# A change to a kernel

A Trainium2 kernel in raw Bass. Each change is traced through the code before it is run; then its result is given, and at the end why.

## The reference

~~~python
import numpy as np
import jax
import jax.numpy as jnp
def _softmax(x, axis=-1):
    return jax.nn.softmax(x, axis=axis)
def _gelu(x):
    return jax.nn.gelu(x, approximate=True)
def _silu(x):
    return jax.nn.silu(x)
def _sigmoid(x):
    return jax.nn.sigmoid(x)
def _layernorm(x, axis=-1, eps=1e-05):
    m = jnp.mean(x, axis=axis, keepdims=True)
    v = jnp.var(x, axis=axis, keepdims=True)
    return (x - m) / jnp.sqrt(v + eps)
def _scatter_add(tgt, idx, src, axis=0):
    return tgt.at[idx].add(src)
def _segment_sum(src, seg, n):
    return jax.ops.segment_sum(src, seg, n)
kernel_name = 'mk_rec_standalone_d1_rec_r8_7edb0b'
def setup_inputs(seed: int=0):
    np.random.seed(seed)
    _w = jnp.asarray
    def _rec_inputs():
        import jax
        import jax.numpy as jnp
        _rk = jax.random.key(seed)
        r_x = -0.000520686 + 1.00062 * jax.random.normal(jax.random.fold_in(_rk, 1), (512, 2, 1024), jnp.float32)
        return r_x
    r_x = _rec_inputs()
    def _L0_rec_setup():
        import jax, jax.numpy as jnp
        import numpy as np
        B, L, D, F = (1024, 2, 1024, 4096)
        key = jax.random.key(seed)
        k1, k2, k3 = jax.random.split(key, 3)
        scale = 1.0 / np.sqrt(D)
        x = jax.random.normal(k1, (B, L, D), dtype=jnp.float32)
        W_enc = jax.random.normal(k2, (L, D, F), dtype=jnp.float32) * scale
        b_enc = jnp.zeros((F,), dtype=jnp.float32)
        W_dec = jax.random.normal(k3, (L, F, D), dtype=jnp.float32) * scale
        b_dec = jnp.zeros((L, D), dtype=jnp.float32)
        return {'x': x, 'W_enc': W_enc, 'b_enc': b_enc, 'W_dec': W_dec, 'b_dec': b_dec}
    _L0_rec_all = _L0_rec_setup()
    _L0_rec_in = {k: v for k, v in _L0_rec_all.items() if k in ('W_enc', 'b_enc', 'W_dec', 'b_dec')}
    del _L0_rec_all
    return {'r_x': r_x, 'L0_rec_W_enc': _L0_rec_in['W_enc'], 'L0_rec_b_enc': _L0_rec_in['b_enc'], 'L0_rec_W_dec': _L0_rec_in['W_dec'], 'L0_rec_b_dec': _L0_rec_in['b_dec']}
def reference(r_x, L0_rec_W_enc, L0_rec_b_enc, L0_rec_W_dec, L0_rec_b_dec):
    import jax
    import jax.numpy as jnp
    def _L0_rec_ref(x, W_enc, b_enc, W_dec, b_dec):
        import jax, jax.numpy as jnp
        import numpy as np
        B, L, D, F = (1024, 2, 1024, 4096)
        f = jax.nn.relu(jnp.einsum('bld,ldf->bf', x, W_enc) + b_enc)
        x_hat = jnp.einsum('bf,lfd->bld', f, W_dec) + b_dec
        return x_hat
    y = _L0_rec_ref(r_x, L0_rec_W_enc, L0_rec_b_enc, L0_rec_W_dec, L0_rec_b_dec)
    return y
_drawn_inputs = setup_inputs
def setup_inputs(seed=0):
    import zlib
    import numpy as np
    out = dict(_drawn_inputs(seed))
    spreads = {'L0_rec_b_enc': (0.0, 0.1), 'L0_rec_b_dec': (0.0, 0.1)}
    factors = {}
    for name, (base, spread) in spreads.items():
        noise = np.random.default_rng([zlib.crc32(name.encode()), seed]).standard_normal(out[name].shape)
        drawn = base * np.exp(spread * noise) if base else spread * noise
        out[name] = jnp.asarray(drawn.astype(out[name].dtype))
    for name, factor in factors.items():
        out[name] = (out[name] * factor).astype(out[name].dtype)
    return out
~~~

## The kernel

This version passes the check below. Lines that stand in the diff are not repeated here, as marked.

~~~python
from contextlib import ExitStack
import concourse.bass as bass
from concourse import mybir
def autoencoder_kernel(nc, xT, w_enc, b_enc, w_dec, b_dec, outT):
    F32 = mybir.dt.float32
    F32R = mybir.dt.float32r
    ACT = mybir.ActivationFunctionType
    ALU = mybir.AluOpType
    P = 128
    K, B = xT.shape
    LAYERS, F, D = w_dec.shape
    HB = B // 2
    C = 512
    PAIRS = 8
    RAW = 4
    WARM = 12
    assert LAYERS == 2 and K == 2 * PAIRS * P and B == 512 and D == 2 * C and F == 8 * C
    RUNS = [("enc1", True, [0, 1, 2, 3], 0), ("enc2", False, [0, 1, 2, 3], 0), ("dec1", False, [0, 1], 0),
            ("dec2", True, [0, 1], 0), ("dec3", True, [1, 0], PAIRS), ("dec4", False, [1, 0], PAIRS)]
# ... lines 20 to 39 stand in the diff
             "dec4": [(False, 2), (False, 3), (False, 4)],
# ... lines 41 to 52 stand in the diff
    TILE_STEP = [1, 2, 3, 4, 5, 5, 6, 6]
# ... lines 54 to 60 stand in the diff
            FORMS_AT.setdefault(form_step(r, i), []).append((r, i))
    w_enc = w_enc.rearrange("l d f -> (l d) f").rearrange("(i p h) f -> i h p f", h=2, p=P)
    x_pairs = xT.rearrange("(i p h) b -> p i h b", h=2, p=P)
    with ExitStack() as ctx:
        def sbuf(name, shape, dt=F32):
            return ctx.enter_context(nc.sbuf_tensor(name, shape, dt))
        def sem(name):
            return ctx.enter_context(nc.semaphore(name))
        place = sbuf("place", [P, 76, HB])
        forms = sbuf("forms", [P, PAIRS, 2, 4, HB], F32R)
        w_raw = sbuf("w_raw", [P, RAW, 4 * C])
        w_split = sbuf("w_split", [P, 2, 2, 2, 2 * C], F32R)
        s_sum = sbuf("s_sum", [P, 2, HB])
        ident = sbuf("ident", [P, P])
        zeros = sbuf("zeros", [P, C], mybir.dt.bfloat16)
        b_enc_sb = sbuf("b_enc_sb", [P, F // P])
# ... lines 77 to 87 stand in the diff
        w_sums_done = sem("w_sums_done")
        hi_done = sem("hi_done")
        lo_done = sem("lo_done")
        form_begun = sem("form_begun")
        form_summed = sem("form_summed")
        form_hi = sem("form_hi")
        form_lo = sem("form_lo")
        multiplied = sem("multiplied")
        copied = sem("copied")
        summed = sem("summed")
        folded = sem("folded")
        transposed = sem("transposed")
        tile_out = sem("tile_out")
        tail_out = [sem("tail_out_act"), sem("tail_out_dve")]
        stored = sem("stored")
        T_PLACE = 72
        X_PLACE = [56, 60, 64, 68, 0, 4, T_PLACE, 48]
        X_AGAIN = 0
        def pair_place(r, i):
            if r < 2:
                return (X_AGAIN if r == 1 and i == PAIRS - 1 else X_PLACE[i]), 2
            q = i + RUNS[r][3]
            return (q // 4) * 16 + (q % 4) * 2, 8
        def whole(block):
            return place[:, block:block + 4, :].rearrange("p (m h) b -> p m (h b)", m=2)
        def out_place(n):
            _, kind, _, c, _ = CHUNKS[n]
            if kind in ("enc1", "enc2"):
                a, b = 8 * (1 + 2 * c), 8 * (2 + 2 * c)
                return a, b, a + 4, b + 4
            if c == 0:
                return 64, T_PLACE, 20, 68
# ... lines 120 to 125 stand in the diff
        def split(s, q, part):
            n = 2 if q == 0 or FOUR[s] else 1
            return w_split[:, s % 2, q, part, 0:n * C]
        def banks(p):
            return sums[:, 2 * p:2 * p + 2, :]
        def form_counts(r, i):
            return r * PAIRS + i + 1
        block = ctx.enter_context(nc.Block())
# ... lines 134 to 141 stand in the diff
                else:
                    row = (i // 4) * 8 * P + (i % 4) * P
                    top, low = w_dec[c, row:row + P, :], w_dec[c, row + 4 * P:row + 5 * P, :]
                if s >= RAW:
                    sp.wait_ge(lo_done, 2 * (s - RAW + 1))
                if four:
                    sp.dma_start(w_pos(s, 0, 2), top).then_inc(w_loaded[s % RAW], 16)
                    sp.dma_start(w_pos(s, 2, 2), low).then_inc(w_loaded[s % RAW], 16)
                else:
                    sp.dma_start(w_pos(s, 0), top[:, C:2 * C]).then_inc(w_loaded[s % RAW], 16)
                    sp.dma_start(w_pos(s, 1, 2), low).then_inc(w_loaded[s % RAW], 16)
            def load_x(i, block, loaded):
                sp.dma_start(whole(block), x_pairs[:, i, :, :]).then_inc(loaded, 16)
            def store(e):
                for t in range(8):
                    if e == 1:
                        sp.wait_ge(tile_out, 32 + t + 1)
                    else:
                        sp.wait_ge(tail_out[t % 2], t // 2 + 1)
# ... lines 161 to 183 stand in the diff
                    load_x(PAIRS - 1, X_AGAIN, x_loaded[PAIRS])
            store(1)
            store(0)
            sp.wait_ge(stored, 16 * 16)
        @block.gpsimd
        def _(pool):
            nc.gpsimd.memset(ident[:], 0.0).then_inc(ident_set, 1)
# ... lines 191 to 203 stand in the diff
                y11, y12, y21, y22 = out_place(n)
                pool.wait_ge(copied, COPIED[n + 1])
                fold(y11, U2)
                pool.wait_ge(summed, SUMMED[n + 1])
                fold(U3, V_PLACE)
                fold(y21, V_PLACE)
                pool.wait_ge(folded, FOLDED[n] + 48)
                fold(y12, U3)
                fold(y22, U3)
        @block.scalar
# ... lines 214 to 222 stand in the diff
                n = 2 if q == 0 or FOUR[s] else 1
                nc.scalar.copy(split(s, q, 0), w_pos(s, 2 * q, n)).then_inc(hi_done, 1)
            def form_his(r, i):
                at, kh = pair_place(r, i)
                if r < 2:
                    act.wait_ge(x_loaded[PAIRS if r == 1 and i == PAIRS - 1 else i], 16)
                else:
# ... lines 230 to 235 stand in the diff
                    act.wait_ge(form_summed, form_counts(r, i))
                    nc.scalar.copy(forms[:, i, 0, 1:4:2, :], s_sum[:]).then_inc(form_hi, 1)
                else:
                    nc.scalar.copy(forms[:, i, 0, 1, :], place[:, at + kh, :]).then_inc(form_hi, 1)
                    act.wait_ge(form_summed, form_counts(r, i))
                    nc.scalar.copy(forms[:, i, 0, 0:3:2, :], s_sum[:]).then_inc(form_hi, 1)
            def copy_out(n, k):
                kind = CHUNKS[n][1]
# ... lines 244 to 249 stand in the diff
                    dst, p = [(y22, 0), (y11, 1), (y12, 2)][k]
                    if n == 8:
                        act.wait_ge(transposed, 32)
                    else:
                        act.wait_ge(form_lo, form_counts(3, 3))
                else:
                    dst, p = [(U2, 0), (U3, 1)][k]
# ... lines 257 to 263 stand in the diff
            def tile(t):
                c, j = t // 8, t % 8
                act.wait_ge(transposed, t + 1)
                src = sums[:, 6 + t % 2, :]
                if c < 4:
                    if t == 0:
                        act.wait_ge(bias_loaded, 32)
                        act.wait_ge(form_lo, form_counts(1, PAIRS - 1))
                    at = 16 * c + 2 * j
                    col = c * 8 + j
                    nc.scalar.activation(place[:, at:at + 2, :], src, ACT.Relu,
                                         bias=b_enc_sb[:, col:col + 1]).then_inc(tile_out, 1)
                else:
                    if t == 32:
                        act.wait_ge(form_lo, form_counts(5, PAIRS - 1))
                    at = OUT_PLACE + 16 + 2 * j
# ... lines 280 to 304 stand in the diff
                for r, i in FORMS_AT.get(s, ()):
# ... lines 306 to 312 stand in the diff
                    tile(32 + j)
            for j in range(0, 8, 2):
                act.wait_ge(transposed, 40 + j + 1)
                at = OUT_PLACE + 2 * j
                nc.scalar.activation(place[:, at:at + 2, :], sums[:, TAIL_BANK[j], :], ACT.Identity,
                                     bias=b_dec_sb[:, j:j + 1]).then_inc(tail_out[0], 1)
        @block.vector
        def _(dve):
            def add(out, a, b, op=ALU.add):
# ... lines 322 to 339 stand in the diff
                n = 2 if q == 0 or FOUR[s] else 1
                add(split(s, q, 1), w_pos(s, 2 * q, n), split(s, q, 0).bitcast(F32),
                    ALU.subtract).then_inc(lo_done, 1)
            def form_sums(r, i):
                at, kh = pair_place(r, i)
                if r < 2:
                    dve.wait_ge(x_loaded[PAIRS if r == 1 and i == PAIRS - 1 else i], 16)
                else:
                    dve.wait_ge(tile_out, 16 if r < 4 else 32)
                if r or i:
                    dve.wait_ge(form_lo, form_counts(r, i) - 1)
                if RUNS[r][1]:
                    add(s_sum[:, 0, :], place[:, at + kh + 1, :], place[:, at + 1, :],
                        ALU.subtract).then_inc(form_begun, 1)
                    dve.wait_ge(form_begun, form_counts(r, i))
                    add(s_sum[:, 1, :], s_sum[:, 0, :], place[:, at, :]).then_inc(form_summed, 1)
                else:
                    add(s_sum[:], place[:, at:at + kh + 1:kh, :], place[:, at + 1:at + kh + 2:kh, :],
                        ALU.subtract).then_inc(form_begun, 1)
                    dve.wait_ge(form_begun, form_counts(r, i))
                    add(s_sum[:, 1, :], s_sum[:, 1, :], s_sum[:, 0, :],
                        ALU.subtract).then_inc(form_summed, 1)
            def form_lo_direct(r, i):
                at, kh = pair_place(r, i)
                dve.wait_ge(form_hi, 2 * form_counts(r, i) - 1)
                if RUNS[r][1]:
                    add(forms[:, i, 1, 0:3:2, :], place[:, at:at + kh + 2:kh + 1, :],
                        forms[:, i, 0, 0:3:2, :].bitcast(F32), ALU.subtract)
                else:
                    add(forms[:, i, 1, 1, :], place[:, at + kh, :],
                        forms[:, i, 0, 1, :].bitcast(F32), ALU.subtract)
            def form_lo_sums(r, i):
                dve.wait_ge(form_hi, 2 * form_counts(r, i))
                which = slice(1, 4, 2) if RUNS[r][1] else slice(0, 3, 2)
                dve.wait_ge(form_summed, form_counts(r, i))
                add(forms[:, i, 1, which, :], s_sum[:], forms[:, i, 0, which, :].bitcast(F32),
                    ALU.subtract).then_inc(form_lo, 1)
            def take_out(n, k):
# ... lines 378 to 384 stand in the diff
                    dve.wait_ge(summed, before)
                if kind == "enc1":
                    dve.wait_ge(copied, COPIED[n] + k)
                    if k == 1:
                        dve.wait_ge(multiplied, ready + 4)
                        op = add(y22, banks(3), y11, sub)
                    elif k == 2:
                        dve.wait_ge(summed, before + 1)
                        op = add(y12, y22, y12, sub)
                    else:
                        op = add(y21, y21, y22, sub)
                elif kind in ("enc2", "dec4"):
                    if n < len(CHUNKS) - 1:
# ... lines 398 to 407 stand in the diff
                        op = add(y21, banks(0), y21, sub)
                    elif k == 3:
                        op = add(y11, y11, banks(1))
                    else:
                        op = add(y12, y12, banks(2))
                else:
                    first = kind == "dec2" or n == UNBROKEN + 1
                    if k == 1:
                        dve.wait_ge(copied, COPIED[n])
                        dve.wait_ge(folded, FOLDED[n])
                        dve.wait_ge(multiplied, ready + 3)
                        op = add(y21, y22 if first else y21, banks(2), sub)
                    else:
                        dve.wait_ge(copied, COPIED[n + 1])
                        dve.wait_ge(multiplied, ready + 4)
# ... lines 423 to 452 stand in the diff
                        take_out(n - 1, m)
                if k == 1 and kind in ("dec2", "dec3"):
# ... lines 455 to 461 stand in the diff
                    lo(s, 0)
                if k == 1 and kind in ("dec2", "dec3"):
# ... lines 464 to 470 stand in the diff
                    form_lo_direct(r, i)
                    form_lo_sums(r, i)
                if k == 1 and kind == "enc1":
                    take_out(n - 1, 2)
                    take_out(n - 1, 3)
            def last_tile(j):
                dve.wait_ge(transposed, 40 + j + 1)
                at = OUT_PLACE + 2 * j
                nc.vector.tensor_scalar(place[:, at:at + 2, :], sums[:, TAIL_BANK[j], :],
                                        b_dec_sb[:, j:j + 1], None, ALU.add).then_inc(tail_out[1], 1)
            for m in range(1, 4):
                take_out(len(CHUNKS) - 1, m)
            last_tile(1)
            last_tile(3)
            take_out(len(CHUNKS) - 1, 4)
            last_tile(5)
# ... lines 487 to 509 stand in the diff
                            if copy:
                                pe.wait_ge(copied, COPIED[n - 1] + number)
                            else:
                                pe.wait_ge(summed, SUMMED[n - 1] + number)
# ... lines 514 to 529 stand in the diff
                for b in range(4):
                    at = (top if b < 2 else low) + (b % 2) * 2 + (j % 4) // 2
                    src = place[:, at, (j % 2) * P:(j % 2 + 1) * P]
                    last = nc.tensor.transpose(sums[:, bank, b * P:(b + 1) * P], src, ident[:])
                last.then_inc(transposed, 1)
            pe.wait_ge(zeros_set, 1)
# ... lines 536 to 543 stand in the diff
                    multiply(s + 1, [0])
                if n in TILED:
                    for j in range(8):
                        if TILE_STEP[j] == k:
                            t = TILED.index(n) * 8 + j
                            if t == 0:
                                pe.wait_ge(ident_set, 2)
                            if j == 0:
                                pe.wait_ge(summed, SUMMED[n])
                            if t >= 2:
                                pe.wait_ge(tile_out, t - 1)
                            transpose(n - 1, j, 6 + t % 2)
            n = len(CHUNKS) - 1
            multiply(STEPS - 2, [1])
            multiply(STEPS - 1, [1])
            multiply(STEPS - 2, [2])
            for j in range(8):
                if j == 4:
                    multiply(STEPS - 1, [2])
                pe.wait_ge(summed, SUMMED[n] + (3 if j < 4 else 4))
                if j < 2:
                    pe.wait_ge(tile_out, 38 + j + 1)
                transpose(n, j, TAIL_BANK[j])
def kernel(r_x, L0_rec_W_enc, L0_rec_b_enc, L0_rec_W_dec, L0_rec_b_dec):
    import numpy as np
    import concourse.bacc as bacc
    from concourse.bass_utils import run_bass_kernel_spmd
    x, w_enc, b_enc, w_dec, b_dec = (np.asarray(a) for a in (
        r_x, L0_rec_W_enc, L0_rec_b_enc, L0_rec_W_dec, L0_rec_b_dec))
    batch, layers, width = x.shape
    arrays = {
        "xT": np.ascontiguousarray(x.reshape(batch, layers * width).T),
        "w_enc": np.ascontiguousarray(w_enc),
        "b_enc": np.ascontiguousarray(b_enc.reshape(-1, 128).T),
        "w_dec": np.ascontiguousarray(w_dec),
        "b_dec": np.ascontiguousarray(b_dec.reshape(-1, 128).T),
    }
    nc = bacc.Bacc("TRN2", target_bir_lowering=False, num_devices=1)
    args = [nc.dram_tensor(name, a.shape, mybir.dt.from_np(a.dtype), kind="ExternalInput").ap()
            for name, a in arrays.items()]
    out = nc.dram_tensor("outT", (layers * width, batch), mybir.dt.float32, kind="ExternalOutput").ap()
    autoencoder_kernel(nc, *args, out)
    result = run_bass_kernel_spmd(nc, [arrays], core_ids=[0])
    outT = result.results[0]["outT"]
    return np.ascontiguousarray(outT.T).reshape(batch, layers, width)
~~~

## The check

Each version is built for the chip and then run in the instruction-level simulator with its race detector on. The run must end, and the outputs must be finite and agree with the reference within bounds. A version can fail by a data race, a semaphore race, a deadlock, NaN or inf, wrong values, a read of memory that it has not written, or a refusal by the build. The simulator fills memory that was never written with NaN and refuses most reads of bytes that still belong to an earlier tile. The race detector takes semaphore waits and drains, with what follows from them, as order. Queue order serves between TensorE's matmuls and transposes, except in the row-tile case below; on another engine it does not order a compute instruction's write after an earlier compute instruction's read, whatever the distance. It also counts as data races, when nothing orders them, two engines on one PSUM bank and 32-partition quadrant, reads included; two matmuls from different row tiles of one tiling mode into one bank and quadrant; and two Pool instructions in which different Q7 cores both read or both write the same 16 partitions, the cores being counted from each operand's start partition. A wait on an engine's compute instruction covers its earlier compute instructions. Most reads of SBUF or PSUM bytes last written under another tensor's name are refused, padding included.

## Change 1, to the kernel above

~~~diff
--- before.py
+++ after.py
@@ -20,20 +20,32 @@
     CHUNKS = [(r, kind, four, c, base) for r, (kind, four, cs, base) in enumerate(RUNS) for c in cs]
     UNBROKEN = 11
     EMPTIED = [0 if n == UNBROKEN else 1 for n in range(len(CHUNKS))]
-    STEPS = len(CHUNKS) * PAIRS
-    RUN_FIRST = [PAIRS * next(n for n, ch in enumerate(CHUNKS) if ch[0] == r) for r in range(len(RUNS))]
-    RUN_LAST = [PAIRS * max(n for n, ch in enumerate(CHUNKS) if ch[0] == r) for r in range(len(RUNS))]
-    FOUR = [CHUNKS[s // PAIRS][2] for s in range(STEPS)]
+    PLAIN = 2
+    TABLE = []
+    for n, (_, kind, _, c, _) in enumerate(CHUNKS):
+        short = c == 0 and kind in ("enc1", "enc2")
+        if n == 0:
+            TABLE += [(n, k, PAIRS - PLAIN + k, True) for k in range(PLAIN)]
+        TABLE += [(n, k + (PLAIN if n == 0 else 0), k, False) for k in range(PAIRS - PLAIN if short else PAIRS)]
+    STEPS = len(TABLE)
+    FIRST = [next(s for s in range(STEPS) if TABLE[s][0] == n) for n in range(len(CHUNKS))]
+    LAST = [max(s for s in range(STEPS) if TABLE[s][0] == n) for n in range(len(CHUNKS))]
+    RUN_LAST = [FIRST[max(n for n, ch in enumerate(CHUNKS) if ch[0] == r)] for r in range(len(RUNS))]
+    FOUR = [CHUNKS[t[0]][2] for t in TABLE]
+    IS_PLAIN = [t[3] for t in TABLE]
     BLOCKS = []
     for s in range(STEPS):
         before = BLOCKS[-1][1] if s else 0
-        BLOCKS.append((before + 2, before + (4 if FOUR[s] else 3)))
+        if IS_PLAIN[s]:
+            BLOCKS.append((before + 4, before + 8))
+        else:
+            BLOCKS.append((before + 2, before + (4 if FOUR[s] else 3)))
     COPIES = {"enc1": 3, "enc2": 0, "dec1": 3, "dec2": 2, "dec3": 2, "dec4": 0}
     SUMS = {"enc1": 3, "enc2": 4, "dec1": 0, "dec2": 2, "dec3": 2, "dec4": 4}
     FOLDS = {"enc1": 0, "enc2": 0, "dec1": 0, "dec2": 5, "dec3": 5, "dec4": 0}
-    FOLDED = [16 * sum(FOLDS[ch[1]] * e for ch, e in zip(CHUNKS[:n], EMPTIED))
+    FOLDED = [(80 if n else 0) + 16 * sum(FOLDS[ch[1]] * e for ch, e in zip(CHUNKS[:n], EMPTIED))
               for n in range(len(CHUNKS) + 1)]
-    COPIED = [sum(COPIES[ch[1]] * e for ch, e in zip(CHUNKS[:n], EMPTIED)) for n in range(len(CHUNKS) + 1)]
+    COPIED = [4 + sum(COPIES[ch[1]] * e for ch, e in zip(CHUNKS[:n], EMPTIED)) for n in range(len(CHUNKS) + 1)]
     SUMMED = [sum(SUMS[ch[1]] * e for ch, e in zip(CHUNKS[:n], EMPTIED)) for n in range(len(CHUNKS) + 1)]
     FREES = {"enc1": [(True, 1), (True, 2), (True, 3), (False, 1)],
              "enc2": [(False, 2), (False, 3), (False, 4)],
@@ -41,12 +53,8 @@
              "dec1": [(True, 1), (True, 2), (True, 3)],
              "dec2": [(True, 1), (True, 2), (False, 1), (False, 2)],
              "dec3": [(True, 1), (True, 2), (False, 1), (False, 2)]}
-    def by_dma(s):
-        return 4 <= s < PAIRS
     def dve_sums_of(s):
-        if by_dma(s):
-            return 2
-        return 3 if FOUR[s] else 1
+        return 0 if IS_PLAIN[s] else 3 if FOUR[s] else 1
     W_SUMS = [0]
     for s in range(STEPS):
         W_SUMS.append(W_SUMS[-1] + dve_sums_of(s))
@@ -54,7 +62,7 @@
     TILED = [n for n, ch in enumerate(CHUNKS)
              if n and (CHUNKS[n - 1][1] == "enc2" or CHUNKS[n - 1][1] == "dec4")]
     def form_step(r, i):
-        return i - 1 if r == 0 else RUN_LAST[r - 1] + 2 + (11 * i + 3) // 7
+        return [0, 1, 1, 2, 3, 4, 5, 7][i] if r == 0 else RUN_LAST[r - 1] + 2 + (11 * i + 3) // 7
     FORMS_AT = {}
     for r in range(len(RUNS)):
         for i in range(PAIRS):
@@ -77,11 +85,10 @@
         b_dec_sb = sbuf("b_dec_sb", [P, LAYERS * D // P])
         sums = ctx.enter_context(nc.psum_tensor("sums", [P, 8, C], F32))
         w_loaded = [sem(f"w_loaded{s}") for s in range(RAW)]
-        w_summed = [sem(f"w_summed{s}") for s in range(RAW)]
         x_loaded = [sem(f"x_loaded{i}") for i in range(PAIRS + 1)]
         piece_loaded = [sem(f"piece_loaded{i}") for i in range(3)]
-        begun_hi = sem("begun_hi")
-        begun_lo = sem("begun_lo")
+        plain_hi = sem("plain_hi")
+        plain_lo = sem("plain_lo")
         bias_loaded = sem("bias_loaded")
         zeros_set = sem("zeros_set")
         ident_set = sem("ident_set")
@@ -120,6 +127,7 @@
             return 0, 8, 12, 4
         V_PLACE, U2, U3 = 16, 24, 28
         OUT_PLACE = 32
+        D_PLACE = [24, 28, 32, 36]
         TAIL_BANK = [6, 7, 0, 1, 2, 3, 4, 5]
         def w_pos(s, p, n=1):
             return w_raw[:, s % RAW, p * C:(p + n) * C]
@@ -134,8 +142,8 @@
         @block.sync
         def _(sp):
             def load_w(s):
-                _, kind, four, c, base = CHUNKS[s // PAIRS]
-                i = s % PAIRS + base
+                _, kind, four, c, base = CHUNKS[TABLE[s][0]]
+                i = TABLE[s][2] + base
                 if kind in ("enc1", "enc2"):
                     cols = slice(c * 2 * C, (c + 1) * 2 * C)
                     top, low = w_enc[i, 0, :, cols], w_enc[i, 1, :, cols]
@@ -161,23 +169,27 @@
                     row = e * D + t * P
                     src = OUT_PLACE + e * 16 + 2 * t
                     sp.dma_start(outT[row:row + P, :], place[:, src:src + 2, :]).then_inc(stored, 16)
-            first_x = whole(X_PLACE[0])
-            sp.dma_start(first_x[:, 0, :], x_pairs[:, 0, 0, :]).then_inc(piece_loaded[0], 16)
-            sp.dma_start(w_pos(0, 0), w_enc[0, 0, :, 0:C]).then_inc(piece_loaded[1], 16)
-            sp.dma_start(first_x[:, 1, :], x_pairs[:, 0, 1, :]).then_inc(x_loaded[0], 16)
-            sp.dma_start(w_pos(0, 1), w_enc[0, 0, :, C:2 * C]).then_inc(piece_loaded[2], 16)
-            sp.dma_start(w_pos(0, 3), w_enc[0, 1, :, C:2 * C]).then_inc(w_loaded[0], 16)
-            sp.dma_start(w_pos(0, 2), w_enc[0, 1, :, 0:C]).then_inc(w_loaded[0], 16)
-            for s in range(1, RAW):
-                load_x(s, X_PLACE[s], x_loaded[s])
-                load_w(s)
+            i = TABLE[0][2]
+            first_x = whole(X_PLACE[i])
+            sp.dma_start(first_x[:, 0, :], x_pairs[:, i, 0, :]).then_inc(piece_loaded[0], 16)
+            sp.dma_start(w_pos(0, 0), w_enc[i, 0, :, 0:C]).then_inc(piece_loaded[1], 16)
+            sp.dma_start(w_pos(0, 1), w_enc[i, 0, :, C:2 * C]).then_inc(piece_loaded[2], 16)
+            sp.dma_start(first_x[:, 1, :], x_pairs[:, i, 1, :]).then_inc(x_loaded[i], 16)
+            sp.dma_start(w_pos(0, 2, 2), w_enc[i, 1, :, 0:2 * C]).then_inc(w_loaded[0], 32)
+            load_x(TABLE[1][2], X_PLACE[TABLE[1][2]], x_loaded[TABLE[1][2]])
+            load_w(1)
+            load_x(0, X_PLACE[0], x_loaded[0])
+            load_x(1, X_PLACE[1], x_loaded[1])
+            load_w(2)
+            load_x(2, X_PLACE[2], x_loaded[2])
+            load_w(3)
             sp.dma_start(b_enc_sb[:], b_enc).then_inc(bias_loaded, 16)
             sp.dma_start(b_dec_sb[:], b_dec).then_inc(bias_loaded, 16)
-            for s in range(RAW, PAIRS):
-                load_x(s, X_PLACE[s], x_loaded[s])
-                load_w(s)
+            for i in range(3, PAIRS - PLAIN):
+                load_x(i, X_PLACE[i], x_loaded[i])
+                load_w(i + 1)
             again = form_step(1, 4) + RAW
-            for s in range(PAIRS, STEPS):
+            for s in range(PAIRS - PLAIN + 1, STEPS):
                 load_w(s)
                 if s == again:
                     sp.wait_ge(form_lo, form_counts(1, 4))
@@ -191,13 +203,18 @@
             pool.wait_ge(ident_set, 1)
             nc.gpsimd.affine_select(out=ident[:], in_=ident[:], compare_op=ALU.not_equal, fill=1.0,
                                     base=0, pattern=[[-1, P]], channel_multiplier=1).then_inc(ident_set, 1)
-            for s in range(PAIRS):
-                if by_dma(s):
-                    pool.wait_ge(w_loaded[s % RAW], 32 * (s // RAW + 1))
-                    pool.dma_start(w_pos(s, 1), w_pos(s, 0),
-                                   accum_op=ALU.add).then_inc(w_summed[s % RAW], 16)
             def fold(dst, src):
                 pool.dma_start(whole(dst), whole(src), accum_op=ALU.add).then_inc(folded, 16)
+            y11, y12, y21, y22 = out_place(0)
+            d11, d12, d21, d22 = D_PLACE
+            pool.wait_ge(copied, 4)
+            pool.wait_ge(summed, SUMMED[1])
+            pool.dma_start(whole(y22), whole(y12)).then_inc(folded, 16)
+            fold(y11, d11)
+            fold(y21, d21)
+            pool.wait_ge(folded, 48)
+            fold(y22, d22)
+            fold(y12, d12)
             for n, (_, kind, _, _, _) in enumerate(CHUNKS):
                 if not FOLDS[kind] or not EMPTIED[n]:
                     continue
@@ -214,9 +231,7 @@
         def _(act):
             def hi(s, q):
                 act.wait_ge(w_loaded[s % RAW], 32 * (s // RAW + 1))
-                if by_dma(s):
-                    act.wait_ge(w_summed[s % RAW], 16)
-                if q or not by_dma(s):
+                if not IS_PLAIN[s]:
                     act.wait_ge(w_sums_done, W_SUMS[s + 1])
                 if s >= 2:
                     act.wait_ge(multiplied, BLOCKS[s - 2][q])
@@ -230,6 +245,8 @@
                     act.wait_ge(tile_out, 16 if r < 4 else 32)
                 if r > 0:
                     act.wait_ge(multiplied, BLOCKS[RUN_LAST[r - 1] + i][1])
+                elif i >= PAIRS - PLAIN:
+                    act.wait_ge(multiplied, BLOCKS[i - PAIRS + PLAIN][1])
                 if RUNS[r][1]:
                     nc.scalar.copy(forms[:, i, 0, 0:3:2, :],
                                    place[:, at:at + kh + 2:kh + 1, :]).then_inc(form_hi, 1)
@@ -244,6 +261,8 @@
                 y11, y12, y21, y22 = out_place(n)
                 if kind == "enc1":
                     dst, p = [(y11, 0), (y12, 1), (y21, 2)][k]
+                    if n == 1:
+                        act.wait_ge(folded, 80)
                     if n >= 2:
                         act.wait_ge(form_lo, form_counts(0, 7) if n == 2 else form_counts(1, 3))
                 elif kind == "dec1":
@@ -257,7 +276,7 @@
                     act.wait_ge(form_lo, form_counts(3, PAIRS - 1))
                     act.wait_ge(summed, SUMMED[n])
                     act.wait_ge(folded, FOLDED[n])
-                act.wait_ge(multiplied, BLOCKS[n * PAIRS + PAIRS - 1][0] - 2 + p + 1)
+                act.wait_ge(multiplied, BLOCKS[LAST[n]][0] - 2 + p + 1)
                 negative = kind != "enc1" and dst in (y22, U3)
                 nc.scalar.activation(whole(dst), banks(p), ACT.Copy,
                                      scale=-1.0 if negative else 1.0).then_inc(copied, 1)
@@ -280,25 +299,39 @@
                     col = D // P + j
                     nc.scalar.activation(place[:, at:at + 2, :], src, ACT.Identity,
                                          bias=b_dec_sb[:, col:col + 1]).then_inc(tile_out, 1)
-            at, kh = pair_place(0, 0)
+            def plain_copy(k):
+                act.wait_ge(multiplied, BLOCKS[PLAIN - 1][0] + k + 1)
+                nc.scalar.copy(whole(D_PLACE[k]), banks(k)).then_inc(copied, 1)
+            i = TABLE[0][2]
+            at, _ = pair_place(0, i)
             act.wait_ge(piece_loaded[0], 16)
-            nc.scalar.copy(forms[:, 0, 0, 0, :], place[:, at, :]).then_inc(begun_hi, 1)
+            nc.scalar.copy(forms[:, i, 0, 0:2, :], place[:, at:at + 2, :]).then_inc(plain_hi, 1)
             act.wait_ge(piece_loaded[1], 16)
-            nc.scalar.copy(split(0, 0, 0)[:, 0:C], w_pos(0, 0)).then_inc(begun_hi, 1)
-            act.wait_ge(x_loaded[0], 16)
-            nc.scalar.copy(forms[:, 0, 0, 2, :], place[:, at + kh + 1, :]).then_inc(form_hi, 1)
-            act.wait_ge(form_summed, 1)
-            nc.scalar.copy(forms[:, 0, 0, 1:4:2, :], s_sum[:]).then_inc(form_hi, 1)
-            act.wait_ge(w_sums_done, 1)
+            nc.scalar.copy(split(0, 0, 0)[:, 0:C], w_pos(0, 0)).then_inc(plain_hi, 1)
+            act.wait_ge(piece_loaded[2], 16)
             nc.scalar.copy(split(0, 0, 0)[:, C:2 * C], w_pos(0, 1)).then_inc(hi_done, 1)
+            act.wait_ge(x_loaded[i], 16)
+            nc.scalar.copy(forms[:, i, 0, 2:4, :], place[:, at + 2:at + 4, :]).then_inc(plain_hi, 1)
             for s in range(STEPS):
-                n, k = s // PAIRS, s % PAIRS
+                n, k = TABLE[s][0:2]
+                if s == 1:
+                    i = TABLE[1][2]
+                    at, _ = pair_place(0, i)
+                    act.wait_ge(x_loaded[i], 16)
+                    nc.scalar.copy(forms[:, i, 0, :, :], place[:, at:at + 4, :]).then_inc(plain_hi, 1)
+                if s == PLAIN:
+                    plain_copy(0)
                 if s:
                     hi(s, 0)
+                if s == PLAIN:
+                    plain_copy(1)
+                    plain_copy(2)
                 emptied = n > 0 and EMPTIED[n - 1]
                 if emptied and k == 1 and COPIES[CHUNKS[n - 1][1]] > 2:
                     copy_out(n - 1, 2)
                 hi(s, 1)
+                if s == PLAIN:
+                    plain_copy(3)
                 if emptied and k == 0 and COPIES[CHUNKS[n - 1][1]] > 1:
                     copy_out(n - 1, 0)
                     copy_out(n - 1, 1)
@@ -306,7 +339,7 @@
                     form_his(r, i)
                 for m in TILED:
                     for j in range(8):
-                        if s == m * PAIRS + TILE_STEP[j] + 2:
+                        if s == FIRST[m] + TILE_STEP[j] + 2:
                             tile(TILED.index(m) * 8 + j)
             for j in range(8):
                 if TILE_STEP[j] + 2 >= PAIRS:
@@ -322,18 +355,16 @@
                 return nc.vector.tensor_tensor(out, a, b, op)
             def w_sums(s):
                 first = W_SUMS[s]
+                if IS_PLAIN[s]:
+                    return
                 dve.wait_ge(w_loaded[s % RAW], 32 * (s // RAW + 1))
-                if by_dma(s):
-                    dve.wait_ge(w_summed[s % RAW], 16)
-                else:
-                    dst, src = (1, 0) if FOUR[s] else (0, 2)
-                    add(w_pos(s, dst), w_pos(s, dst), w_pos(s, src)).then_inc(w_sums_done, 1)
-                    if not FOUR[s]:
-                        return
-                    first += 1
-                    dve.wait_ge(w_sums_done, first)
+                dst, src = (1, 0) if FOUR[s] else (0, 2)
+                add(w_pos(s, dst), w_pos(s, dst), w_pos(s, src)).then_inc(w_sums_done, 1)
+                if not FOUR[s]:
+                    return
+                dve.wait_ge(w_sums_done, first + 1)
                 add(w_pos(s, 3), w_pos(s, 3), w_pos(s, 1)).then_inc(w_sums_done, 1)
-                dve.wait_ge(w_sums_done, first + 1)
+                dve.wait_ge(w_sums_done, first + 2)
                 add(w_pos(s, 2), w_pos(s, 2), w_pos(s, 3)).then_inc(w_sums_done, 1)
             def lo(s, q):
                 dve.wait_ge(hi_done, 2 * s + q + 1)
@@ -378,7 +409,7 @@
                 kind = CHUNKS[n][1]
                 y11, y12, y21, y22 = (whole(at) for at in out_place(n))
                 u2, v = whole(U2), whole(V_PLACE)
-                ready = BLOCKS[n * PAIRS + PAIRS - 1][0] - 2
+                ready = BLOCKS[LAST[n]][0] - 2
                 before = SUMMED[n]
                 sub = ALU.subtract
                 if k == 1 and before:
@@ -398,10 +429,11 @@
                         dve.wait_ge(multiplied, ready + (1 if k <= 2 else k - 1))
                     else:
                         dve.wait_ge(multiplied, BLOCKS[STEPS - 3][1] + 2 * (1 if k <= 2 else k - 1))
-                    if kind == "dec4":
-                        dve.wait_ge(folded, FOLDED[n])
+                    first_chunk = kind == "enc2" and CHUNKS[n][3] == 0
+                    if kind == "dec4" or first_chunk:
+                        dve.wait_ge(folded, 80 if first_chunk else FOLDED[n])
                     if k == 1:
-                        op = add(y22, y12 if kind == "enc2" else y22, banks(0), sub)
+                        op = add(y22, y12 if kind == "enc2" and not first_chunk else y22, banks(0), sub)
                     elif k == 2 and kind == "enc2":
                         op = add(y21, y21, banks(0))
                     elif k == 2:
@@ -423,30 +455,28 @@
                         op = add(v, banks(3), u2, sub)
                 op.then_inc(summed, 1)
             nc.vector.memset(zeros[:], 0.0).then_inc(zeros_set, 1)
-            at, kh = pair_place(0, 0)
-            dve.wait_ge(begun_hi, 1)
-            add(forms[:, 0, 1, 0, :], place[:, at, :], forms[:, 0, 0, 0, :].bitcast(F32),
-                ALU.subtract).then_inc(begun_lo, 1)
-            dve.wait_ge(begun_hi, 2)
+            i = TABLE[0][2]
+            at, _ = pair_place(0, i)
+            dve.wait_ge(plain_hi, 1)
+            add(forms[:, i, 1, 0:2, :], place[:, at:at + 2, :], forms[:, i, 0, 0:2, :].bitcast(F32),
+                ALU.subtract).then_inc(plain_lo, 1)
+            dve.wait_ge(plain_hi, 2)
             add(split(0, 0, 1)[:, 0:C], w_pos(0, 0), split(0, 0, 0)[:, 0:C].bitcast(F32),
-                ALU.subtract).then_inc(begun_lo, 1)
-            form_sums(0, 0)
-            dve.wait_ge(piece_loaded[2], 16)
-            add(w_pos(0, 1), w_pos(0, 1), w_pos(0, 0)).then_inc(w_sums_done, 1)
-            dve.wait_ge(form_hi, 1)
-            add(forms[:, 0, 1, 2, :], place[:, at + kh + 1, :], forms[:, 0, 0, 2, :].bitcast(F32),
-                ALU.subtract)
-            form_lo_sums(0, 0)
+                ALU.subtract).then_inc(plain_lo, 1)
             dve.wait_ge(hi_done, 1)
             add(split(0, 0, 1)[:, C:2 * C], w_pos(0, 1), split(0, 0, 0)[:, C:2 * C].bitcast(F32),
                 ALU.subtract).then_inc(lo_done, 1)
-            dve.wait_ge(w_loaded[0], 32)
-            dve.wait_ge(w_sums_done, 1)
-            add(w_pos(0, 3), w_pos(0, 3), w_pos(0, 1)).then_inc(w_sums_done, 1)
-            dve.wait_ge(w_sums_done, 2)
-            add(w_pos(0, 2), w_pos(0, 2), w_pos(0, 3)).then_inc(w_sums_done, 1)
+            dve.wait_ge(plain_hi, 3)
+            add(forms[:, i, 1, 2:4, :], place[:, at + 2:at + 4, :], forms[:, i, 0, 2:4, :].bitcast(F32),
+                ALU.subtract).then_inc(plain_lo, 1)
+            lo(0, 1)
+            i = TABLE[1][2]
+            at, _ = pair_place(0, i)
+            dve.wait_ge(plain_hi, 4)
+            add(forms[:, i, 1, :, :], place[:, at:at + 4, :], forms[:, i, 0, :, :].bitcast(F32),
+                ALU.subtract).then_inc(plain_lo, 1)
             for s in range(STEPS):
-                n, k = s // PAIRS, s % PAIRS
+                n, k = TABLE[s][0:2]
                 kind = CHUNKS[n - 1][1] if n and EMPTIED[n - 1] else None
                 if k == 1 and kind in ("enc2", "dec4"):
                     for m in range(1, 5):
@@ -455,7 +485,7 @@
                     take_out(n - 1, 1)
                 for r, i in FORMS_AT.get(s, ()):
                     form_sums(r, i)
-                late = s < PAIRS or k == 1 and kind in ("dec2", "dec3")
+                late = s < PLAIN + 2 or k == 1 and kind in ("dec2", "dec3")
                 if s + 1 < STEPS and not late:
                     w_sums(s + 1)
                 if s:
@@ -464,7 +494,8 @@
                     take_out(n - 1, 2)
                 if k == 1 and kind == "enc1":
                     take_out(n - 1, 1)
-                lo(s, 1)
+                if s:
+                    lo(s, 1)
                 if late:
                     w_sums(s + 1)
                 for r, i in FORMS_AT.get(s, ()):
@@ -487,23 +518,46 @@
             last_tile(7)
         @block.tensor
         def _(pe):
+            def split_product(out, form, cols, slot, w_hi, w_lo, start, stop):
+                for m in range(2):
+                    v_hi = forms[:, slot, 0, form, m * P:(m + 1) * P]
+                    v_lo = forms[:, slot, 1, form, m * P:(m + 1) * P]
+                    nc.tensor.matmul(out[:, m, :], v_hi, w_hi[:, cols], start=start, stop=False)
+                    nc.tensor.matmul(out[:, m, :], v_lo, w_hi[:, cols], start=False, stop=False)
+                    last = nc.tensor.matmul(out[:, m, :], v_hi, w_lo[:, cols], start=False, stop=stop)
+                last.then_inc(multiplied, 1)
+            def multiply_plain(s):
+                slot = TABLE[s][2]
+                for q in range(2):
+                    for d in ((0, 2, 1, 3) if q == 0 else (0, 1, 2, 3)):
+                        if s == 0 and q == 0 and d == 0:
+                            pe.wait_ge(plain_lo, 2)
+                        elif s == 0 and q == 0 and d == 1:
+                            pe.wait_ge(lo_done, 1)
+                        elif d == 0:
+                            pe.wait_ge(hi_done, 2 * s + q + 1)
+                            pe.wait_ge(lo_done, 2 * s + q + 1)
+                            pe.wait_ge(plain_lo, 3 if s == 0 else 4)
+                        cols = slice((d % 2) * C, (d % 2 + 1) * C)
+                        split_product(banks(d), 2 * q + d // 2, cols, slot, split(s, q, 0), split(s, q, 1),
+                                      s == 0 and q == 0, s == PLAIN - 1 and q == 1)
             def multiply(s, products):
-                n, k = s // PAIRS, s % PAIRS
-                r, kind, four, c, _ = CHUNKS[n]
-                if n * PAIRS == RUN_FIRST[r] and s > 0:
-                    pe.wait_ge(form_lo, form_counts(r, k))
+                n, k, slot, _ = TABLE[s]
+                kind = CHUNKS[n][1]
+                r = CHUNKS[n][0]
+                if s <= LAST[1] or FIRST[n] == min(FIRST[m] for m, ch in enumerate(CHUNKS) if ch[0] == r):
+                    pe.wait_ge(form_lo, form_counts(r, slot))
+                if kind == "enc2" and n == 5:
+                    pe.wait_ge(form_lo, form_counts(r, slot))
                 for p in products:
                     q = p // 2
-                    if s == 0 and p == 0:
-                        pe.wait_ge(begun_lo, 2)
-                    elif s == 0 and p == 1:
-                        pe.wait_ge(form_lo, 1)
-                        pe.wait_ge(lo_done, 1)
-                    elif p % 2 == 0:
+                    if p % 2 == 0:
                         pe.wait_ge(hi_done, 2 * s + q + 1)
                         pe.wait_ge(lo_done, 2 * s + q + 1)
-                    begins = k == 0 and n != UNBROKEN + 1
-                    if begins and n > 0:
+                    begins = (s == FIRST[n] or s == PLAIN) and n != UNBROKEN + 1
+                    if s == PLAIN:
+                        pe.wait_ge(copied, p + 1)
+                    elif begins and n > 0:
                         old = FREES[CHUNKS[n - 1][1]]
                         if p < len(old):
                             copy, number = old[p]
@@ -514,16 +568,8 @@
                         elif kind == "dec2":
                             pe.wait_ge(tile_out, 32)
                     cols = slice((p % 2) * C, (p % 2 + 1) * C)
-                    w_hi, w_lo = split(s, q, 0)[:, cols], split(s, q, 1)[:, cols]
-                    for m in range(2):
-                        out = sums[:, 2 * p + m, :]
-                        v_hi = forms[:, k, 0, p, m * P:(m + 1) * P]
-                        v_lo = forms[:, k, 1, p, m * P:(m + 1) * P]
-                        nc.tensor.matmul(out, v_hi, w_hi, start=k == 0 and n != UNBROKEN + 1, stop=False)
-                        nc.tensor.matmul(out, v_lo, w_hi, start=False, stop=False)
-                        last = nc.tensor.matmul(out, v_hi, w_lo, start=False,
-                                                stop=k == PAIRS - 1 and n != UNBROKEN)
-                    last.then_inc(multiplied, 1)
+                    split_product(banks(p), p, cols, slot, split(s, q, 0), split(s, q, 1),
+                                  begins, s == LAST[n] and n != UNBROKEN)
             def transpose(n, j, bank):
                 y11, y12, y21, y22 = out_place(n)
                 top, low = (y11, y21) if j < 4 else (y12, y22)
@@ -536,8 +582,10 @@
             for _ in range(WARM):
                 nc.tensor.matmul(sums[:, 7, :], zeros[:, 0:P], zeros[:], start=True, stop=True)
             for s in range(STEPS):
-                n, k = s // PAIRS, s % PAIRS
-                if s < STEPS - 2:
+                n, k = TABLE[s][0:2]
+                if IS_PLAIN[s]:
+                    multiply_plain(s)
+                elif s < STEPS - 2:
                     multiply(s, range(4 if FOUR[s] else 3))
                 elif s == STEPS - 2:
                     multiply(s, [0])
~~~

### Trace

1. Hunks in order.
- Tables: `TABLE` gives each step (chunk, k, slot, plain). `BLOCKS`, `FIRST`, `LAST` and `RUN_LAST` follow from it.
- `by_dma` goes. `dve_sums_of` is 0 for plain steps.
- `form_step(0, i)` becomes `[0, 1, 1, 2, 3, 4, 5, 7][i]`, where it was `i - 1`.
- Semaphores: `w_summed`, `begun_hi` and `begun_lo` go; `plain_hi` and `plain_lo` come. `D_PLACE = [24, 28, 32, 36]` lies in `place`.
- SP: new load order, one DMA with increment 32, `load_w` reads `TABLE`.
- Pool: weight sums by DMA go; one copy and four folds for chunk 0 come.
- ACT: plain hi copies, `plain_copy`, a `folded` wait at n == 1, a slot guard in `form_his`.
- DVE: plain lo subtractions, `w_sums` without DMA, `take_out` changed for the first enc2 chunk, loop edits.
- PE: `split_product`, `multiply_plain`, `multiply` by slot.

2. Tables by hand. Chunk 0 has steps 0 and 1 plain with slots 6 and 7, then steps 2..7 with slots 0..5. Chunks 1..3 start at 8, 16 and 24. Chunk 4 (enc2, c = 0) is short: steps 32..37, slots 0..5. Chunk 5 starts at 38. `BLOCKS[0]` = (4, 8), `BLOCKS[1]` = (12, 16), and step 2 ends at 20. These match the eight `multiplied` increments per plain step from `multiply_plain`.

3. Does the plain arithmetic cover pairs 6 and 7? `place[:, at:at + 4]` holds (h, batch half). `multiply_plain` uses form `2 * q + d // 2`, so q is h, `d // 2` is the batch half and `d % 2` the column half. Banks d take the four blocks of the full product. `start` is set only at s == 0, q == 0, once for each bank, so no later `first_mm` clears the sums. The product is right.

4. Does the fold give the right sum? After enc1, y22 is an intermediate and enc2 formerly wrote y22 = y12 - bank. Pool waits `copied` 4 and `summed` 3, copies y12 to y22, adds d11 and d21, waits `folded` 48, then adds d22 and d12. `take_out` for chunk 4 then subtracts from y22 after `folded` 80. The wait at 48 separates the copy's read of y12 from the later add into y12, and its write of y22 from the add into y22. The values agree.

5. `D_PLACE` 24..39 is exactly chunk 1's output (a = 24, b = 32). `copy_out(1, 0)` waits `folded` 80, and DVE's first write there waits `copied` COPIED[1] + 1 = 8, which that copy supplies. That reuse is closed.

6. Weight semaphore: one DMA of increment 32 replaces two of 16, and `hi(0, 1)` waits 32. The Trainium skill's DMA page says the excess of a larger multiple of 16 is added by the sequencer, so only 32 means landed. No early pass there.

7. Slots 6 and 7 are reused by forms (0, 6) and (0, 7). ACT waits `multiplied` 8 and 16 by `BLOCKS[i - PAIRS + PLAIN][1]`; DVE's lo writes wait on the `form_hi` that follows. Ordered.

8. Now the start-up streams, because form (0, 0) moved into the loop. ACT's preamble in queue order: wait `piece_loaded[0]`, copy, `plain_hi` 1; wait `piece_loaded[1]`, copy, `plain_hi` 2; wait `piece_loaded[2]`, copy, `hi_done` 1; wait `x_loaded[6]`, copy, `plain_hi` 3. The fourth increment stands in the loop, under `if s == 1:`.

9. ACT at s = 0: `hi(0, 0)` is skipped, `plain_copy` is not due, and `hi(0, 1)` waits `w_loaded[0]` 32, passes, and makes `hi_done` 2. Then `for r, i in FORMS_AT.get(s, ()):` runs. Is step 0 a key of `FORMS_AT`? `form_step(0, 0)` is 0, so yes, with (0, 0); formerly it was -1 and the loop never met it. `form_his(0, 0)` waits `x_loaded[0]` 16, then, as RUNS[0][1] is True, copies forms 0 and 2 (`form_hi` 1), then does `act.wait_ge(form_summed, form_counts(r, i))`, which is 1.

10. Who raises `form_summed` to 1? Only `form_sums` on DVE. DVE's preamble: waits `plain_hi` 1 and 2, `hi_done` 1, `plain_hi` 3, runs `lo(0, 1)` on `hi_done` 2, then `dve.wait_ge(plain_hi, 4)`. Only after that subtraction does its loop at s = 0 reach `form_sums(0, 0)`.

11. Join the two. ACT sits at s = 0 waiting for `form_summed` 1 and cannot reach `if s == 1:`. DVE sits in its preamble waiting for `plain_hi` 4, which only that s == 1 copy gives. Could another engine supply either count? Every printed increment of `plain_hi` is on ACT, and both printed increments of `form_summed` are inside `form_sums`. Each instruction stream issues past a wait only when it is met, so neither moves. PE finishes plain step 0 (`plain_lo` 3, `lo_done` 2) and then stops at step 1 for `hi_done` 3, which stands behind ACT's wait. Pool stops at `copied` 4. SP stops once it needs `lo_done` past 2. The cycle depends on no timing.

12. Remaining places. The later forms (1, i) fall at steps 26..37, and `RUN_LAST[0]` = 24 gives the right slot guard; chunk 5 waits `form_lo` for slots 6 and 7. X_AGAIN loads at s = 36, after form (1, 4) at step 32. `tile` steps count from `FIRST[m]` and stay within eight-step chunks. Removing `begun_*` and `w_summed` leaves no printed wait on them. The new copies and subtractions use float32r outputs in SBUF or read PSUM on ACT, as those engines allow. SBUF does not grow.

13. Weighing. Arithmetic, folds and later reuse of memory hold, and no race is seen among the instructions before the stop. The cycle between ACT's `form_his(0, 0)` and DVE's `dve.wait_ge(plain_hi, 4)` occurs on every schedule at the first step. The forecast is a deadlock before any output is stored.

Verdict before the run: it deadlocks (chance of passing: 3 in 100).

### Result

The version deadlocked.

~~~text
DeadlockException: Deadlock detected!
simulate(): machine quiescent with 18 timeline(s) still parked — deadlock:
  core 0 I-1950: parked on SemWait { wait: SyncWait { sync_type: semaphore, id: 116, ant_name: Some("plain_hi"), wait_mode: sem_ge_imm, wait_value: Some(4), wait_reg: None }, receive_overhead_ns: 7 }
  core 0 I-3629: parked on SemWait { wait: SyncWait { sync_type: semaphore, id: 122, ant_name: Some("hi_done"), wait_mode: sem_ge_imm, wait_value: Some(3), wait_reg: None }, receive_overhead_ns: 12 }
  core 0 I-481: parked on SemWait { wait: SyncWait { sync_type: semaphore, id: 129, ant_name: Some("copied"), wait_mode: sem_ge_imm, wait_value: Some(4), wait_reg: None }, receive_overhead_ns: 8 }
  core 0 I-527: parked on SemWait { wait: SyncWait { sync_type: semaphore, id: 125, ant_name: Some("form_summed"), wait_mode: sem_ge_imm, wait_value: Some(1), wait_reg: None }, receive_overhead_ns: 8 }
[cut]
~~~

## Trying a fix

Step 11 found it: I-1950 is DVE's `plain_hi` 4, I-527 ACT's `form_summed` 1. ACT's copy must precede its loop. `form_step` also puts (0, 1) and (0, 2) at step 1, where DVE's second `form_sums` awaits `form_lo` 2, raised later on DVE; separate steps avoid this.

~~~diff
--- before.py
+++ after.py
@@ -63,5 +63,5 @@
              if n and (CHUNKS[n - 1][1] == "enc2" or CHUNKS[n - 1][1] == "dec4")]
     def form_step(r, i):
-        return [0, 1, 1, 2, 3, 4, 5, 7][i] if r == 0 else RUN_LAST[r - 1] + 2 + (11 * i + 3) // 7
+        return i if r == 0 else RUN_LAST[r - 1] + 2 + (11 * i + 3) // 7
     FORMS_AT = {}
     for r in range(len(RUNS)):
@@ -313,11 +313,10 @@
             act.wait_ge(x_loaded[i], 16)
             nc.scalar.copy(forms[:, i, 0, 2:4, :], place[:, at + 2:at + 4, :]).then_inc(plain_hi, 1)
+            i = TABLE[1][2]
+            at, _ = pair_place(0, i)
+            act.wait_ge(x_loaded[i], 16)
+            nc.scalar.copy(forms[:, i, 0, :, :], place[:, at:at + 4, :]).then_inc(plain_hi, 1)
             for s in range(STEPS):
                 n, k = TABLE[s][0:2]
-                if s == 1:
-                    i = TABLE[1][2]
-                    at, _ = pair_place(0, i)
-                    act.wait_ge(x_loaded[i], 16)
-                    nc.scalar.copy(forms[:, i, 0, :, :], place[:, at:at + 4, :]).then_inc(plain_hi, 1)
                 if s == PLAIN:
                     plain_copy(0)
~~~

ACT now raises `plain_hi` to 4 before `form_his(0, 0)`, so DVE reaches `form_sums(0, 0)`. One form per step lets each `form_lo` precede the next sum. Form (0, i) is made at step i and first multiplied at step i + 2 for slots 0 to 5, so no wait turns back. The pair 7 load needs no semaphore. The risk is a later race or count in the folds or the short enc2 chunk, hidden until now. Chance of passing: 82 in 100.

The patched version passed the check.

The run confirms that the start-up and all later steps end with right values and no race, in the check, not on a chip. It cures both cycles; neither edit ran alone. The messages show only the first cycle; the second is read from the code. "ACT's copy must precede its loop" is too strict: to break the first cycle it is enough that the copy precedes ACT's first `form_summed` wait. `hi(0, 1)` now stands behind the wait on `x_loaded[7]`, and forms (0, 2) to (0, 6) come one step later. "The pair 7 load needs no semaphore" is false: ACT waits `x_loaded[i]` for it; SP issues it before any wait.

## Why change 1 failed

The rule is that a stream stays parked at an unmet wait, so an increment behind that wait in the same stream cannot be the one that leads to meeting it. The earlier kernel put ACT's first `form_summed` wait in its preamble, where DVE reached `form_sums(0, 0)` with no wait on ACT past `begun_hi` 2.

The second fault obeys the same rule within one queue: an engine cannot wait for its own later instruction. The old `i - 1` gave no step more than one form of run 0. The Trainium skill's hang page lists unsatisfiable waits as a cause of hangs, so a chip would hang too.

The trace in hindsight. Steps 9 to 11 decided it and hold. Step 12 is false in "stay within eight-step chunks": `TILE_STEP` ends in 6, and 6 + 2 = 8 is the first step of the next chunk. Step 12 also went over the remaining places without the two forms of step 1, so the self-wait on `form_lo` 2 was missed; the patched version removes it. The first result left the fold values of step 4 untested, since Pool never passed `copied` 4; the patched version ran them and its outputs agree with the reference.

To carry over. When work moves within an engine's stream, as from a preamble into a loop, write each engine's waits and increments in queue order around the move. Look for a wait whose needed increment stands, on another engine, behind a wait that this engine can meet only by a later instruction of its own. Where one step now takes two items, check that the second's wait does not need an increment that the first makes only later on the same queue.
